# A change to a kernel

A Trainium2 kernel in raw Bass. Each change is traced through the code before it is run; then its result is given, and at the end why.

## The inputs

From the reference program:

~~~python
kernel_name = 'mk_flamingo_gated_d4_seqx_r4_73cd3e'
~~~

The reference program's inputs, by name, type and shape:

~~~text
x: float32 [16, 128, 256]
ctx_1024: float32 [16, 128, 256]
mask_BxSxS2_ik1: int32 [16, 128, 128]
g_xattn: float32 [4]
g_ffn: float32 [4]
L0_ffn_norm1_w: float32 [256]
L0_ffn_Wq: float32 [256, 256]
L0_ffn_Wk: float32 [256, 64]
L0_ffn_Wv: float32 [256, 64]
L0_ffn_Wo: float32 [256, 256]
L0_ffn_norm2_w: float32 [256]
L0_ffn_router_w: float32 [256, 8]
L0_ffn_router_b: float32 [8]
L0_ffn_W1: float32 [8, 256, 1024]
L0_ffn_b1: float32 [8, 1024]
L0_ffn_W2: float32 [8, 256, 1024]
L0_ffn_b2: float32 [8, 1024]
L0_ffn_W3: float32 [8, 1024, 256]
L0_ffn_b3: float32 [8, 256]
L1_xattn_Wq: float32 [256, 256]
L1_xattn_bq: float32 [256]
L1_xattn_Wk: float32 [256, 256]
L1_xattn_bk: float32 [256]
L1_xattn_Wv: float32 [256, 256]
L1_xattn_bv: float32 [256]
L1_xattn_Wo: float32 [256, 256]
L1_xattn_bo: float32 [256]
L1_ffn_sg_w: float32 [512, 256]
L1_ffn_su_w: float32 [512, 256]
L1_ffn_sd_w: float32 [256, 512]
L1_ffn_router_w: float32 [8, 256]
L1_ffn_routing_bias: float32 [8]
L1_ffn_wg: float32 [8, 512, 256]
L1_ffn_wu: float32 [8, 512, 256]
L1_ffn_wd: float32 [8, 256, 512]
L2_xattn_w_sim: float32 [768]
L2_xattn_b_sim: float32 [1]
L2_xattn_W_qv: float32 [1024, 256]
L2_xattn_b_qv: float32 [256]
L2_ffn_clip_x: float32 [1]
L2_ffn_clip_down: float32 [1]
L2_ffn_w_gate: float32 [704, 256]
L2_ffn_w_up: float32 [704, 256]
L2_ffn_w_down: float32 [256, 704]
L3_xattn_gamma: float32 [256]
L3_xattn_beta: float32 [256]
L3_ffn_Wg: float32 [4, 256]
L3_ffn_bg: float32 [4]
L3_ffn_Wi: float32 [1024, 256]
L3_ffn_Wo: float32 [256, 1024]
L3_ffn_A: float32 [4, 4, 256]
L3_ffn_B: float32 [4, 1024, 4]
~~~

## The kernel

This version passes the check below. Parts that the changes do not touch are left out, as marked.

~~~python
from contextlib import ExitStack
import numpy as np
import concourse.bass as bass
from concourse import mybir
ALU = mybir.AluOpType
ACT = mybir.ActivationFunctionType
AX = mybir.AxisListType.X
F32 = mybir.dt.float32
BF16 = mybir.dt.bfloat16
F32R = mybir.dt.float32r
I32 = mybir.dt.int32
U32 = mybir.dt.uint32
B, S, D = 16, 128, 256
P = 128
KD = D // P
T = B * S
# ... lines 17 to 27 left out
ROUTED = (2 * T + 8 * (SLOTS - 1)) // SLOTS
# ... lines 29 to 55 left out
def build(nc, I, out):
# ... lines 57 to 59 left out
    def sb_in(ctx, name, shape, dt=F32):
        return ctx.enter_context(nc.sbuf_tensor(name, shape, dt))
# ... lines 62 to 71 left out
    with top:
# ... lines 73 to 81 left out
        PS = top.enter_context(nc.psum_tensor("PS", [P, NB, BANK], F32))
# ... lines 83 to 85 left out
        def new_zt(ctx):
            nonlocal ZT
            names["ZT"] = names.get("ZT", 0) + 1
            ZT = sb_in(ctx, f"ZT{names['ZT']}", [P, KD, T])
# ... lines 90 to 96 left out
        CTXT = sb_in(context, "CTXT", [P, KD, T])
# ... lines 98 to 270 left out
        def project(tag, W, sources, jobs_of, ones=None, loads=(), combine=None):
            BLOCKS = T // BANK
# ... lines 273 to 511 left out
        def l0_attention():
            layernorm("l0a_ln", rms=True, have_stats=True)
            with ExitStack() as c:
                new_zt(c)
                AO = sb_in(c, "l0a_AO", [P, B, D])
                with ExitStack() as c2:
                    V = sb_in(c2, "l0a_V", [P, B, NG, DH + 1])
                    QT = sb_in(c2, "l0a_QT", [P, KD, T])
                    KT = sb_in(c2, "l0a_KT", [P, KD, T])
# ... lines 521 to 605 left out
                with ExitStack() as c3:
                    WO = sb_in(c3, "l0a_WO", [P, KD, D])
                    SQ = sb_in(c3, "l0a_SQ", [P, 2, D])
                    transpose_all("l0a_ao", AO, ZT,
                                  loads=[(WO[:, :, :], I["L0_ffn_Wo"].rearrange("(k p) n -> p k n", p=P))])
# ... lines 611 to 615 left out
                    rows_out("l0a_o", WO, ZT, add_h, square)
# ... lines 617 to 643 left out
        def l1_tiles():
            for name, shape in (("V", [P, B, NH, DH + 1]), ("KT", [P, KD, T]),
# ... lines 646 to 658 left out
        def l1_attention():
            with ExitStack() as c:
                new_zt(c)
                WO = sb_in(c, "l1a_WO", [P, KD, D])
                AO = Z
                with ExitStack() as c2:
                    QT = sb_in(c2, "l1a_QT", [P, KD, T])
                    with ExitStack() as c3:
                        W = sb_in(c3, "l1a_WQ", [P, KD, D])
                        layernorm("l1a_ln", have_stats=True, turned=True, loads=[
                            (W[:, :, :], I["l1_wq_t"].rearrange("(k p) n -> p k n", p=P)),
                            (WO[:, :, :], I["l1_wo_t"].rearrange("(k p) n -> p k n", p=P))])
# ... lines 671 to 674 left out
                add_product("l1a_o", [(ZT, k) for k in range(KD)], WO, l1["BR"][:, 1, :], 1)
# ... lines 676 to 895 left out
        def expert_tiles(tag, weights):
            FF, bias, U, DN = weights.FF, weights.bias, weights.U, weights.DN
            s_up, s_down = weights.s_up, weights.s_down
            NF = FF // P
# ... lines 900 to 1289 left out
        class SharedExpert:
# ... lines 1291 to 1294 left out
            def run(self, tag, lo, hi, split=None, on_sp=None, on_pool=None, combine=None):
                UH, UL, DH, DL = self.UH, self.UL, self.DH, self.DL
                NF, TOK = self.FF // P, 256
                R = TOK // P
                BLOCKS = (hi - lo) // R
                with ExitStack() as c:
# ... lines 1301 to 1306 left out
                    s_wh, s_wl, s_ch, s_cl, s_up, s_silu, s_hr, s_hh, s_hl, s_y, s_out = (
# ... lines 1308 to 1314 left out
                    with nc.Block() as block:
# ... lines 1316 to 1324 left out
                        def _(pe):
                            def down(n):
                                for r in range(R):
                                    b = n * R + r
                                    if r == 0:
                                        pe.wait_ge(s_hh, NF * (n + 1))
                                        pe.wait_ge(s_hl, NF * (n + 1))
                                        if split:
                                            pe.wait_ge(s_wh, KD + 1)
                                            pe.wait_ge(s_wl, KD + 1)
# ... lines 1335 to 1341 left out
                            for u, (n, f) in enumerate(units):
# ... lines 1343 to 1345 left out
                                if u == 0 and split:
                                    pe.wait_ge(s_wh, KD)
                                    pe.wait_ge(s_wl, KD)
# ... lines 1349 to 1387 left out
                        def _(dve):
# ... lines 1389 to 1404 left out
                            if split:
                                for k in range(KD):
                                    dve.wait_ge(s_wh, k + 1)
                                    nc.vector.tensor_tensor(UL[:, k, :, :], split[0][:, k, :, :],
                                                            UH[:, k, :, :].bitcast(F32), ALU.subtract).then_inc(s_wl, 1)
                                dve.wait_ge(s_wh, KD + 1)
                                nc.vector.tensor_tensor(DL[:, :, :], split[1][:, :, :], DH[:, :, :].bitcast(F32),
                                                        ALU.subtract).then_inc(s_wl, 1)
# ... lines 1413 to 1525 left out
        def l2_attention():
# ... lines 1527 to 1529 left out
            with ExitStack() as c:
# ... lines 1531 to 1536 left out
                ZW = sb_in(c, "l2a_ZW", [P, KD, T])
                E = sb_in(c, "l2a_E", [P, B, S])
                ET = sb_in(c, "l2a_ET", [P, B, S])
                CQ = sb_in(c, "l2a_CQ", [P, KD, T])
                CW = sb_in(c, "l2a_CW", [P, B, D])
                WB = sb_in(c, "l2a_WB", [P, 4, KD, D])
# ... lines 1543 to 1567 left out
                with nc.Block() as block:
# ... lines 1569 to 1575 left out
                    def _(pe):
# ... lines 1577 to 1636 left out
                        def out_rows(b):
# ... lines 1638 to 1646 left out
                            for k in range(KD):
                                ins = nc.tensor.matmul(obank(b), ZT[:, k, tok(b)], WB[:, b % 4, k, :],
# ... lines 1649 to 1677 left out
                    def _(pool):
# ... lines 1679 to 1683 left out
                        def weights(b):
# ... lines 1685 to 1687 left out
                            for k in range(KD):
                                nc.gpsimd.tensor_scalar(WB[:, b % 4, k, :], WQ[:, 3 * KD + k, :], HC[:, k, b:b + 1], None,
                                                        ALU.mult).then_inc(s_st, 1)
                            for k in range(KD):
                                pool.wait_ge(s_st, KD * b + k + 1)
                                nc.gpsimd.tensor_tensor(WB[:, b % 4, k, :], WB[:, b % 4, k, :], WQ[:, k, :],
# ... lines 1694 to 1869 left out
        def l2_ffn():
# ... lines 1871 to 1873 left out
            with ExitStack() as c:
# ... lines 1875 to 1884 left out
                ZQT = sb_in(c, "l2f_ZQT", [P, KD, T], BF16)
                TMPQ = sb_in(c, "l2f_TMPQ", [P, 2, T])
# ... lines 1887 to 1985 left out
                H = sb_in(c, "l2f_H", [P, NC6, T])
                HQ = sb_in(c, "l2f_HQ", [P, NC6, T], BF16)
                SG = sb_in(c, "l2f_SG", [P, 2, BANK])
                HM = sb_in(c, "l2f_HM", [P, NC6 * (T // BANK)])
                s_g, s_s, s_h, s_m, s_0 = (sem(f"l2f_{n}") for n in ("up", "silu", "hidden", "largest", "cleared"))
                units = [(n, ch) for n in range(T // BANK) for ch in range(NC6)]
# ... lines 1992 to 2208 left out
                            nc.vector.tensor_reduce(NM[:, 0, b:b + 1], sbank(b), AX, ALU.max, negate=True).then_inc(s_max, 1)
                            dve.wait_ge(s_max, b + 1)
                            nc.vector.tensor_scalar(NM[:, 1, b:b + 1], NM[:, 0, b:b + 1], D ** -0.5, None,
                                                    ALU.mult).then_inc(s_sh, 1)
                        def recip(b):
                            dve.wait_ge(s_exp, b + 1)
                            nc.vector.reciprocal(RS[:, 1, b:b + 1], RS[:, 0, b:b + 1]).then_inc(s_rec, 1)
                        def copy_e(b):
                            dve.wait_ge(s_etr, b + 1)
                            nc.vector.tensor_copy(ET[:, b, :], ebank(b)).then_inc(s_et, 1)
                        def y_stats(b):
                            dve.wait_ge(s_y, b + 1)
                            nc.vector.bn_stats(STATS[:, b, :], Y[:, b, :]).then_inc(s_ys, 1)
                        def x_stats(b):
                            dve.wait_ge(s_x, b + 1)
                            stats(b, X).then_inc(s_xst, 1)
                        row_scales(ch, s_var, 0, HEAD)
                        row_scales(ch, s_var, HEAD, B)
                        negative(0)
                        row_factors(dve, ch, s_sd, 1, s_ok, 0, HEAD)
                        normalise(0)
                        row_factors(dve, ch, s_sd, 2, s_ok, HEAD, B)
                        dve.wait_ge(s_gl, 16)
                        nc.vector.tensor_scalar(GB[:, :, :], GB[:, :, :], GATES[:, 3:4], None, ALU.mult).then_inc(s_gb, 1)
                        for t in range(STEPS):
                            if t % 2 == 0 and t + 2 < B:
                                normalise(t + 2)
                            if t % 2 == 0 and t < B:
                                columns(t)
                            if t in (1, 4, 7):
                                negative(t // 3 + 1)
                            if 1 <= t <= B:
                                largest(t - 1)
                            if 3 <= t < B + 3:
                                copy_e(t - 3)
                            if 2 <= t < B + 2:
                                recip(t - 2)
                            if 5 <= t < B + 5:
                                y_stats(t - 5)
                        dve.wait_ge(s_ys, B)
                        row_scales(ch, s_var, 0, B)
                        row_factors(dve, ch, s_sd, 3, s_ok, 0, B)
                        for b in range(B + 3):
                            if b < B:
                                dve.wait_ge(s_hat, b + 1)
                                nc.vector.tensor_tensor(Z[:, b, :], Z[:, b, :], GB[:, 0, :], ALU.mult).then_inc(s_gm, 1)
                            if b >= 3:
                                x_stats(b - 3)
        def l3_ffn():
            FF, E4, RK = 1024, 4, 4
            NF = FF // P
            NBK, R = T // BANK, BANK // P
            FIRST = R
            RING, HELD = 6, 4
            RS = 2 * 32 + E4 * RK
            NG3 = E4 + E4 * RK
            with ExitStack() as c:
                new_zt(c)
                WI = sb_in(c, "l3f_WI", [P, KD, FF])
                WO = sb_in(c, "l3f_WO", [P, NF, D])
                WIH, WIL = (sb_in(c, f"l3f_WI{n}", [P, KD, FF], F32R) for n in "HL")
                WOH, WOL = (sb_in(c, f"l3f_WO{n}", [P, NF, D], F32R) for n in "HL")
                BM = sb_in(c, "l3f_BM", [RS, FF])
                BMS = sb_in(c, "l3f_BMS", [RS, FF], F32R)
                LT = sb_in(c, "l3f_LT", [RS, 2, T], F32R)
                GA = sb_in(c, "l3f_GA", [P, KD, NG3])
                BG = sb_in(c, "l3f_BG", [P, E4])
                LG = sb_in(c, "l3f_LG", [P, B, E4])
                SC = sb_in(c, "l3f_SC", [P, B, 8])
                M8 = sb_in(c, "l3f_M8", [P, B, 8])
                IX = sb_in(c, "l3f_IX", [P, B, 8], U32)
                IXF = sb_in(c, "l3f_IXF", [P, B, 2])
                OH = sb_in(c, "l3f_OH", [P, 2, B, E4])
                MX = sb_in(c, "l3f_MX", [P, 3, B])
                RT = sb_in(c, "l3f_RT", [P, 3, B])
                LW = sb_in(c, "l3f_LW", [P, 2, B, E4 * RK])
                LR = sb_in(c, "l3f_LR", [P, 2, B, E4 * RK], F32R)
                LO = sb_in(c, "l3f_LO", [P, 2, B, RS])
                DG = sb_in(c, "l3f_DG", [P, 2, R, P])
                ONES = sb_in(c, "l3f_ONES", [P, P])
# ... lines 2289 to 2295 stand in the diff
                names_ = ("small_loaded", "wi_loaded", "wo_loaded", "steps", "x_stats", "var", "sd", "rstd", "z_dve", "z_act",
                          "turned", "zt_dve", "zt_act", "low", "logits", "exp", "zeroed", "chosen", "weights_high", "bm_high",
                          "weights_low", "bm_low", "diag", "piece", "piece_copied", "cols_high", "cols_low", "first", "second",
                          "first_read", "second_read", "hidden", "hidden_high", "hidden_low", "down_chunks", "x", "gated",
                          "stored", "ratio")
                (s_ld, s_wi, s_wo, s_st, s_xs, s_var, s_sd, s_ok, s_zd, s_za, s_tr, s_ztd, s_zta, s_l, s_lg, s_ex, s_one, s_lo,
                 s_wh, s_bh, s_wl, s_bl, s_dg, s_pc, s_cp, s_ch, s_cl, s_p1, s_p2, s_h1, s_h2, s_h, s_hh, s_hl, s_o, s_x,
                 s_gw, s_out, s_rt) = (sem(f"l3f_{n}") for n in names_)
                units = [(n, f) for n in range(NBK) for f in range(NF)]
                N = len(units)
                pairs = B // 2
                turn_bank = lambda i: PS[:, 6 if i % 2 else 4, :].rearrange("p (k b s) -> p k b s", k=KD, b=2)
                low = (PS[:, 5, 0:FIRST * NG3].rearrange("p (b n) -> p b n", n=NG3),
                       PS[:, 7, 0:(B - FIRST) * NG3].rearrange("p (b n) -> p b n", n=NG3))
                group = (slice(0, FIRST), slice(FIRST, B))
                rows_bank = lambda n, r: PS[:, 4 + 2 * (n % 2) + r // 2, (r % 2) * D:(r % 2 + 1) * D]
                piece_bank = lambda q: q if q < 3 else 6 + q % 2
                PIECES = 3 * NBK
                first_piece = {6: (3, 5), 7: (5, 6), 9: (6, 8), 10: (8, 10), 11: (10, 12)}
                SPLIT = FIRST + 4
                with nc.Block() as block:
                    @block.sync
                    def _(sp):
                        for tile, array in ((GA[:, :, :], I["l3_ga"].rearrange("(k p) n -> p k n", p=P)),
                                            (BG[:, :], I["l3_bg_rows"]), (BM[:, :], I["l3_bm"])):
                            sp.dma_start(tile, array).then_inc(s_ld, 16)
                        sp.dma_start(WI[:, :, :], I["l3_wi_t"].rearrange("(k p) n -> p k n", p=P)).then_inc(s_wi, 16)
                        sp.dma_start(WO[:, :, :], I["l3_wo_t"].rearrange("(k p) n -> p k n", p=P)).then_inc(s_wo, 16)
                        for n in range(NBK):
                            sp.wait_ge(s_x, R * (n + 1))
                            sp.dma_start(out[n * R:(n + 1) * R].rearrange("b s d -> s b d"),
                                         X[:, n * R:(n + 1) * R, :]).then_inc(s_out, 16)
                        sp.wait_ge(s_out, 16 * NBK)
                    @block.tensor
                    def _(pe):
                        def turn(i):
                            pe.wait_ge(s_zd, i + 1)
                            pe.wait_ge(s_za, i + 1)
                            if i >= 2:
                                pe.wait_ge(s_zta if i % 2 else s_ztd, i // 2)
                            for k in range(KD):
                                for j in range(2):
                                    ins = nc.tensor.transpose(turn_bank(i)[:, k, j, :],
                                                              Z[:, 2 * i + j, k * P:(k + 1) * P], IDENT)
                            ins.then_inc(s_tr, 1)
                        def logits(g, lo, hi):
                            pe.wait_ge(s_ztd, hi // 4)
                            pe.wait_ge(s_zta, hi // 4)
                            for b in range(lo, hi):
                                for k in range(KD):
                                    ins = nc.tensor.matmul(low[g][:, b - group[g].start, :], ZT[:, k, b * S:(b + 1) * S],
                                                           GA[:, k, :], start=(k == 0), stop=(k == KD - 1),
                                                           skip_group_check=True)
                            ins.then_inc(s_l, 1)
                        def piece(q):
                            n, what = q // 3, q % 3
                            bank = PS[:, piece_bank(q), :]
                            if q >= 5:
                                pe.wait_ge(s_cp, q - 1)
                            if what < 2:
                                pe.wait_ge(s_lo, 1 if n == 0 else 2)
                                for r in range(R):
                                    ins = nc.tensor.transpose(bank[0:RS, r * P:(r + 1) * P], LO[:, what, n * R + r, :], IDENT)
                            else:
                                pe.wait_ge(s_dg, n + 1)
                                ins = nc.tensor.matmul(bank, ONES[:, :], DG[:, n % 2, :, :], start=True, stop=True)
                            ins.then_inc(s_pc, 1)
                        def first(u):
                            n, f = units[u]
# ... lines 2365 to 2371 stand in the diff
                            for p, (w, x, k) in enumerate(passes):
                                nc.tensor.matmul(PS[:, u % 4, :], w[:, k, f * P:(f + 1) * P], x[:, n % 2, k, :],
                                                 start=(p == 0), stop=False, skip_group_check=True)
                            nc.tensor.matmul(PS[:, u % 4, :], BMS[:, f * P:(f + 1) * P],
                                             LT[:, 0, n * BANK:(n + 1) * BANK],
                                             start=False, stop=True, skip_group_check=True).then_inc(s_p1, 1)
                        def second(u):
                            n, f = units[u]
                            pe.wait_ge(s_h1, u + 1)
                            nc.tensor.matmul(PS[:, u % 4, :], BMS[:, f * P:(f + 1) * P],
                                             LT[:, 1, n * BANK:(n + 1) * BANK], start=False, stop=True,
                                             skip_group_check=True).then_inc(s_p2, 1)
                        def down(u):
                            n, f = units[u]
                            pe.wait_ge(s_hh, u + 1)
                            pe.wait_ge(s_hl, u + 1)
                            if u == 0:
                                pe.wait_ge(s_wl, 2)
                            if f == 0 and n == 1:
                                pe.wait_ge(s_cp, PIECES)
                            if f == 0 and n >= 2:
                                pe.wait_ge(s_x, R * (n - 1))
                            for r in range(R):
                                for p, (h, w) in enumerate(((HH, WOH), (HH, WOL), (HL, WOH))):
                                    ins = nc.tensor.matmul(rows_bank(n, r), h[:, u % RING, r * P:(r + 1) * P],
                                                           w[:, f, :], start=(f == 0 and r % 2 == 0 and p == 0),
                                                           stop=(f == NF - 1 and r % 2 == 1 and p == 2),
                                                           skip_group_check=True)
                            ins.then_inc(s_o, 1)
                        pe.wait_ge(s_ld, 48)
                        turn(0)
                        turn(1)
                        logits(0, 0, FIRST)
                        for i in range(2, pairs):
                            turn(i)
                        logits(1, FIRST, SPLIT)
                        pe.wait_ge(s_one, 3)
                        for q in range(3):
                            piece(q)
                        pe.wait_ge(s_bh, 1)
                        pe.wait_ge(s_bl, 1)
                        pe.wait_ge(s_wl, 1)
                        for u in range(N + 6):
                            if u < N:
                                first(u)
                            if u < 2:
                                logits(1, SPLIT + u * 4, SPLIT + u * 4 + 4)
                            if 2 <= u < N + 2:
                                second(u - 2)
                            if u in first_piece:
                                for q in range(*first_piece[u]):
                                    piece(q)
                            if u >= 6:
                                down(u - 6)
                    @block.scalar
                    def _(act):
                        def deviation(n, lo, hi):
                            act.wait_ge(s_var, n)
                            nc.scalar.activation(SMALL[:, 1, lo:hi], SMALL[:, 0, lo:hi], ACT.Sqrt).then_inc(s_sd, 1)
                        def normalise(b):
                            act.wait_ge(s_ok, 1 if b < FIRST else 2)
                            nc.scalar.activation(Z[:, b, :], X[:, b, :], ACT.Identity, bias=SMALL[:, 2, b:b + 1],
                                                 scale=RSTD[:, b:b + 1]).then_inc(s_za, 1)
                        def columns(i):
                            act.wait_ge(s_tr, i + 1)
                            nc.scalar.copy(pair_target(ZT, i), turn_bank(i)).then_inc(s_zta, 1)
                        def exponential(g):
                            act.wait_ge(s_lg, g + 1)
                            nc.scalar.activation(LG[:, group[g], :], LG[:, group[g], :], ACT.Exp).then_inc(s_ex, 1)
                        def cols_high(n):
                            act.wait_ge(s_ztd, n + 1)
                            act.wait_ge(s_zta, n + 1)
                            if n >= 2:
                                act.wait_ge(s_p1, NF * (n - 1))
                            nc.scalar.copy(CH[:, n % 2, :, :], ZT[:, :, n * BANK:(n + 1) * BANK]).then_inc(s_ch, 1)
                        def copy_piece(q):
                            n, what = q // 3, q % 3
                            act.wait_ge(s_pc, q + 1)
                            cols = slice(n * BANK, (n + 1) * BANK)
# ... lines 2451 to 2458 stand in the diff
                            if u >= HELD:
                                act.wait_ge(s_h, u - HELD + 1)
                            nc.scalar.activation(HA(u), PS[:, u % 4, :], ACT.Relu).then_inc(s_h1, 1)
                        def hidden_high(u):
                            act.wait_ge(s_h, u + 1)
                            if u >= RING:
                                act.wait_ge(s_o, u - RING + 1)
                            nc.scalar.copy(HH[:, u % RING, :], HR(u)).then_inc(s_hh, 1)
                        deviation(1, 0, FIRST)
                        deviation(2, FIRST, B)
                        normalise(1)
                        normalise(3)
                        columns(1)
                        for i in range(2, pairs):
                            normalise(2 * i + 1)
                        act.wait_ge(s_wi, 16)
                        nc.scalar.copy(WIH[:, :, :], WI[:, :, :]).then_inc(s_wh, 1)
                        columns(3)
                        exponential(0)
                        cols_high(0)
                        columns(5)
                        columns(7)
                        act.wait_ge(s_ld, 48)
                        nc.scalar.copy(BMS[:, :], BM[:, :]).then_inc(s_bh, 1)
                        act.wait_ge(s_wo, 16)
                        nc.scalar.copy(WOH[:, :, :], WO[:, :, :]).then_inc(s_wh, 1)
                        for q in range(2):
                            copy_piece(q)
                        copy_piece(2)
                        for u in range(N + 3):
                            if u < N:
                                read(u)
                            if u == 2:
                                exponential(1)
                            if u == 3:
                                cols_high(1)
                            if u in first_piece:
                                for q in range(*first_piece[u]):
                                    copy_piece(q)
                            if u >= 3:
                                hidden_high(u - 3)
                            if u < N and units[u][1] == 1 and 2 <= units[u][0] + 1 < NBK:
                                cols_high(units[u][0] + 1)
                    @block.gpsimd
                    def _(pool):
                        def diagonal(n):
                            pool.wait_ge(s_rt, 1 if n == 0 else 2)
                            if n >= 2:
                                pool.wait_ge(s_pc, 3 * (n - 1))
                            nc.gpsimd.tensor_tensor(
                                DG[:, n % 2, :, :],
                                IDENT.rearrange("p (o s) -> p o s", o=1).broadcast_to([P, R, P]),
                                RT[:, 1, n * R:(n + 1) * R].rearrange("p (b o) -> p b o", o=1).broadcast_to([P, R, P]),
                                ALU.mult).then_inc(s_dg, 1)
                        nc.gpsimd.memset(SC[:, :, :], -1.0).then_inc(s_one, 1)
                        nc.gpsimd.memset(LO[:, :, :, :], 0.0).then_inc(s_one, 1)
                        nc.gpsimd.memset(ONES[:, :], 1.0).then_inc(s_one, 1)
                        for n, (lo, raw, high) in enumerate(((WIL, WI, WIH), (WOL, WO, WOH))):
                            pool.wait_ge(s_wh, n + 1)
                            nc.gpsimd.tensor_tensor(lo[:, :, :], raw[:, :, :], high[:, :, :].bitcast(F32),
                                                    ALU.subtract).then_inc(s_wl, 1)
                            if n == 0:
                                diagonal(0)
                        for u in range(N):
                            pool.wait_ge(s_h1, u + 1)
                            pool.wait_ge(s_h2, u + 1)
                            if u >= HELD:
                                pool.wait_ge(s_hl, u - HELD + 1)
                            nc.gpsimd.tensor_tensor(HR(u), HA(u), HB(u), ALU.add).then_inc(s_h, 1)
                            if u in (3, 6, 8):
                                diagonal({3: 1, 6: 2, 8: 3}[u])
                    @block.vector
                    def _(dve):
                        ch = Chain(dve, s_st)
                        col = lambda v, n: v.rearrange("p (b o) -> p b o", o=1).broadcast_to([P, v.shape[1], n])
                        def normalise(b):
                            nc.vector.tensor_scalar(Z[:, b, :], X[:, b, :], MV[:, b, 0:1], RSTD[:, b:b + 1],
                                                    ALU.subtract, ALU.mult).then_inc(s_zd, 1)
                        def columns(i):
                            dve.wait_ge(s_tr, i + 1)
# ... lines 2539 to 2604 left out
                        def read(u):
                            n, f = units[u]
                            dve.wait_ge(s_p2, u + 1)
                            if f == 0:
                                dve.wait_ge(s_cp, 3 * (n + 1))
                            if u >= HELD:
                                dve.wait_ge(s_h, u - HELD + 1)
                            nc.vector.scalar_tensor_tensor(out=HB(u), in0=PS[:, u % 4, :], scalar=0.0,
                                                           in1=WB[:, n * BANK:(n + 1) * BANK],
# ... lines 2614 to 2680 left out
def kernel(**inputs):
# ... lines 2682 to 2687 left out
    cols = lambda v: v.reshape(-1, P).T
    arrays = {
        "x": a["x"],
        "ctx_1024": a["ctx_1024"],
        "ctx_T": a["ctx_1024"].reshape(T, D).T,
# ... lines 2693 to 2720 left out
    arrays["l1_shared_up"] = up(a["L1_ffn_sg_w"].T[None], a["L1_ffn_su_w"].T[None])[0]
    arrays["l1_shared_down"] = down(a["L1_ffn_sd_w"].T[None])[0]
    arrays["l1_rw_t"] = a["L1_ffn_router_w"].T
    arrays["l1_rb_rows"] = rows(a["L1_ffn_routing_bias"])
    arrays["l2_wsim_cols"] = a["L2_xattn_w_sim"].reshape(3, KD, P).transpose(2, 0, 1)
    w1 = a["L2_xattn_w_sim"][:D].reshape(KD, P).T
# ... lines 2727 to 2736 left out
    arrays["l3_ga"] = _np.concatenate([a["L3_ffn_Wg"].T, a["L3_ffn_A"].reshape(16, D).T], axis=1)
# ... lines 2738 to 2740 left out
    arrays["l3_wi_t"] = a["L3_ffn_Wi"].T
    arrays["l3_wo_t"] = a["L3_ffn_Wo"].T
    for w in "qkvo":
        arrays[f"l1_w{w}_t"] = a[f"L1_xattn_W{w}"].T
# ... lines 2745 to 2754 left out
~~~

## The check

Each version is built for the chip and then run in the instruction-level simulator with its race detector on. The run must end, and the outputs must be finite and agree with the reference within bounds. A version can fail by a data race, a semaphore race, a deadlock, NaN or inf, wrong values, a read of memory that it has not written, or a refusal by the build. The simulator fills memory that was never written with NaN and refuses most reads of bytes that still belong to an earlier tile.

## Change 1, to the kernel above

~~~diff
--- before.py
+++ after.py
@@ -2289,7 +2289,7 @@
                 CH, CL = (sb_in(c, f"l3f_C{n}", [P, 2, KD, BANK], F32R) for n in "HL")
                 HH, HL = (sb_in(c, f"l3f_H{n}", [P, RING, BANK], F32R) for n in "HL")
                 HA = lambda u: WI.rearrange("p k f -> p (k f)")[:, (u % HELD) * BANK:(u % HELD + 1) * BANK]
-                WB = WO.rearrange("p n d -> p (n d)")
+                WB = sb_in(c, "l3f_WB", [P, T])
                 zrow = Z.rearrange("p b d -> p (b d)")
                 HB = lambda u: zrow[:, (u % HELD) * BANK:(u % HELD + 1) * BANK]
                 HR = lambda u: zrow[:, (HELD + u % HELD) * BANK:(HELD + u % HELD + 1) * BANK]
@@ -2365,7 +2365,9 @@
                             if f == 0:
                                 pe.wait_ge(s_ch, n + 1)
                                 pe.wait_ge(s_cl, n + 1)
-                                pe.wait_ge(s_cp, 3 * (n + 1))
+                                pe.wait_ge(s_cp, 3 * n + 2)
+                            if u == 2:
+                                pe.wait_ge(s_cp, 3)
                             if u >= 4:
                                 pe.wait_ge(s_h2, u - 3)
                             passes = [(w, x, k) for k in range(KD) for w, x in ((WIH, CH), (WIH, CL), (WIL, CH))]
@@ -2451,8 +2453,6 @@
                             if what < 2:
                                 nc.scalar.copy(LT[:, what, cols], PS[0:RS, piece_bank(q), :]).then_inc(s_cp, 1)
                             else:
-                                if n == 0:
-                                    act.wait_ge(s_wl, 2)
                                 nc.scalar.copy(WB[:, cols], PS[:, piece_bank(q), :]).then_inc(s_cp, 1)
                         def read(u):
                             act.wait_ge(s_p1, u + 1)
~~~

### Trace

1. The diff, hunk by hunk.
   - Hunk 1: `WB` stops being a view of `WO` and becomes an own SBUF tile `l3f_WB`, `[P, T]`, fp32, T = 2048, 8192 bytes per partition.
   - Hunk 2: in PE `first(u)`, the wait at f == 0 falls from `s_cp` 3(n+1) to 3n+2. A wait for `s_cp` 3 is added at u == 2. These touch PSUM banks 0-3 and `LT`.
   - Hunk 3: ACT `copy_piece` loses `act.wait_ge(s_wl, 2)` before the first `WB` write.

2. Space for hunk 1. Visible l3 tiles, in KiB:
   - ZT 16, WI 8, WO 8, WIH/WIL 16, WOH/WOL 16, BM and BMS 8, LT 16: 88.
   - LO 10, DG 4, ONES 0.5, and about 7 of small tiles.
   - CH/CL 16, HH/HL 24.
   - X and Z add 32.

   With the new 8 this gives about 189.5, against roughly 208 usable by the Trainium skill's SBUF page. `CTXT` (16) lives on a separate stack, `context`, whose closing line is left out. If still open, `CTXT` alone would bring this to about 205.5, before globals and anything else left out, which would be tight at best. The total cannot be closed from the printed lines, and no printed line shows an overflow.

3. Who writes `WB`? `nc.scalar.copy(WB[:, cols], PS[:, piece_bank(q), :])` runs for q = 2, 5, 8, 11, covering columns 0-511, 512-1023, 1024-1535 and 1536-2047: all 2048. The DVE reader has `dve.wait_ge(s_cp, 3 * (n + 1))` at f == 0: 3 at u = 0, 6 at u = 8, 12 at u = 24. Each value includes that block's `WB` piece. The DVE never relied on PE for this. ACT writing SBUF from PSUM is legal, and so is the DVE read of one PSUM and one SBUF input.

4. Does the smaller wait leave `LT` unwritten? `first` reads `LT[:, 0]`, piece 3n, counted at 3n+1. `second` reads `LT[:, 1]`, piece 3n+1, counted at 3n+2. `second(u)` has no `s_cp` wait, but PE has already passed `first(u)`. For n = 0 the wait is 2, for n = 1 it is 5, for n = 3 it is 11. Only ACT increments `s_cp` in the printed lines, in q order, so each count names its pieces. Both halves are present.

5. Do the first matmuls collide with pieces in banks 0-2? `piece_bank` gives 0, 1, 2 for q = 0, 1, 2, and `first(u)` writes bank u % 4.
   - u = 0: `s_cp` ≥ 2 means bank 0 has been read; u = 1 likewise covers bank 1. ACT may still read bank 2 then, a different bank.
   - u = 2: the added wait, `pe.wait_ge(s_cp, 3)`, sits before the passes.
   - u = 3: bank 3 holds no piece.
   - u = 4: bank 0 again, guarded by `pe.wait_ge(s_h2, u - 3)`.

   `second(0)` follows `first(2)`, in its own bank 0. The bank 2 suspicion closes at the new wait.

6. Later blocks: at u = 8 the count is 5, so ACT may still be reading piece 5 in bank 7. `first(8)` writes bank 0. `down` reaches banks 6 and 7 only at u = 8 of the `down` index, issued in trip 14, after `pe.wait_ge(s_cp, PIECES)` = 12. Piece 6 waits `s_cp` 5 (piece 4, bank 6) and piece 7 waits 6 (piece 5, bank 7). No reuse leaned on the old wait.

7. What did `s_wl` 2 protect? ACT overwrote `WO` while Pool read `WO` for `WOL`. `WB` no longer touches `WO`, so that hazard is gone. Could it also have covered `HA`, which overlays `WI`? ACT `read(0)` writes `HA(0)` after `act.wait_ge(s_p1, 1)`. PE raises that only after `pe.wait_ge(s_wl, 1)`, which Pool's `WIL` subtraction raises on completion, itself after `s_wh` 1. So both reads of `WI` are finished. `WOL` for PE keeps its own wait: `if u == 0: pe.wait_ge(s_wl, 2)` in `down`.

8. Deadlock? The waits only shrink. `copy_piece(2)` needs `s_pc` 3, from PE's piece(2), issued before `first(0)`; it needs `s_dg` 1 from `diagonal(0)`, which Pool issues before `WOL`. `s_cp` 3 therefore does not depend on `first(0..2)`, and ACT issues `copy_piece(2)` before `read(0)`. For n = 1, count 5 needs pieces 3 and 4, issued in trip 6 before trip 8. ACT copies them in its own trip 6, after `read(6)`, which needs `first(6)`, already past. No cycle forms.

9. Weighing. The riskiest new access is PE writing bank 2 under the shortened wait, closed by `pe.wait_ge(s_cp, 3)` at u == 2; the `HA` overlay closes through `s_wl` 1 and `s_p1`. The remaining doubt is 8 KiB of space with `CTXT`'s lifetime left out. The forecast is a pass.

Verdict before the run: it passes the check (chance of passing: 87 in 100).

### Result

The version passed the check. It also gave the right result on a Trainium2 chip.

## Why change 1 passed

A near version failed with a data race:

~~~text
PsumBankConflict: PSUM bank conflict (core 0): PE WRITE(PS) and the earlier Activation READ(PS) both use PSUM bank 2, partitions 0-31, and nothing orders them: the earlier instruction is Activation instruction #1804 and engine PE is only synchronized with Activation instructions through #1803.
Prior Instruction I-15619 : ACT TensorCopy wait:S[l3f_piece]>=3 out=[dt.float32@l3f_WB_set:[[2048, 128], [1, 512]]] in=[dt.float32@PS_set+1024:[[4096, 128], [1, 512]]]  update:S[l3f_piece_copied]++1
[cut]
~~~

From that version to this one:

~~~diff
--- before.py
+++ after.py
@@ -2367,4 +2367,6 @@
                                 pe.wait_ge(s_cl, n + 1)
                                 pe.wait_ge(s_cp, 3 * n + 2)
+                            if u == 2:
+                                pe.wait_ge(s_cp, 3)
                             if u >= 4:
                                 pe.wait_ge(s_h2, u - 3)
~~~

The weakest place is PSUM bank 2. `piece_bank` puts piece 2 there, and ACT's `copy_piece(2)` reads it into `WB`, raising `s_cp` to 3. `first(2)` then writes bank u % 4 = 2. With `pe.wait_ge(s_cp, 3 * n + 2)`, block 0 starts at `s_cp` 2, so only banks 0 and 1 are known to be read. `if u >= 4` does not yet apply. The added `pe.wait_ge(s_cp, 3)` at u == 2 orders that read before the write.

The near version lacks exactly those two lines. Its message names the ACT copy that waits for `l3f_piece` 3, reads `PS` from element 1024 (2 × 512, bank 2) and writes `l3f_WB`. PE was synchronized only through #1803, one instruction short of that copy, #1804. The PE writer's id is cut; it is likely the first matmul of `first(2)`. The rule comes from the message and the Trainium skill's PSUM page: two engines must not touch one bank and quadrant together.

The other two edits hold together: `WB` has its own bytes, so the removed `act.wait_ge(s_wl, 2)` no longer has a read of `WO` to protect, and DVE still waits for `3 * (n + 1)` before reading `WB`.

The trace in hindsight. Step 5 decided it: it walked u = 0 to 4 over banks 0 to 3 and closed bank 2 at the added wait, the very conflict the near run reports. Recounted: `LT` halves are counted at 3n+1 and 3n+2, giving 2, 5 and 11 for n = 0, 1 and 3; `down` index 8 falls in trip 14; the listed tiles sum to 88 KiB and the total to about 189.5 KiB. Step 2 left the space open because the line closing `CTXT`'s stack is left out; the build and the pass settle that it fits. Step 8's freedom from deadlock is borne out by the run ending. The chip result was also right.

To carry over. When a wait on a producer count is lowered because the first consumer needs fewer pieces, check also which PSUM banks the uncounted pieces still occupy, and that the first later write to each such bank waits for its read.
